# A change to a kernel

A Trainium2 kernel in raw Bass. Each change is traced through the code before it is run; then its result is given, and at the end why.

## The inputs

From the reference program:

~~~python
kernel_name = 'mk_flamingo_gated_d1_seqx_r4_30bc59'
~~~

The reference program's inputs, by name, type and shape:

~~~text
x: float32 [32, 112, 512]
ctx_2048: float32 [32, 375, 512]
mask_BxS2_bk0: bool [32, 375]
g_xattn: float32 [1]
g_ffn: float32 [1]
L0_ffn_Wg: float32 [512, 8]
L0_ffn_W: float32 [8, 512, 512]
L0_ffn_b: float32 [8, 512]
~~~

## The kernel

This version passes the check below. Parts that the changes do not touch are left out, as marked.

~~~python
from contextlib import ExitStack
import concourse.bass as bass
from concourse import mybir
F32 = mybir.dt.float32
F32R = mybir.dt.float32r
BF16 = mybir.dt.bfloat16
I32 = mybir.dt.int32
U32 = mybir.dt.uint32
U8 = mybir.dt.uint8
ALU = mybir.AluOpType
ACT = mybir.ActivationFunctionType
AX = mybir.AxisListType
P = 128
EPS = 1e-5
MASKED = -float(2**104)
TURN = 4
class Stage:
    def __init__(self, eng, name, shift):
        self.eng, self.reg = eng, eng.alloc_register(name)
        eng.reg_mov(self.reg, TURN + shift + 1)
    def number(self, j):
        return j.at + 1 if j.turn is None else self.eng.snap(self.reg)
    def begin(self, j):
        if j.turn is not None:
            self.eng.reg_add(self.reg, self.reg, 1)
class Count:
    def __init__(self, at, turn=None):
        self.at, self.turn = at, turn
    def plus(self, n):
        return Count(self.at + n, self.turn)
    def times(self, factor, more=0):
        if self.turn is None:
            return factor * self.at + more
        return self.turn * (factor * TURN) + (factor * self.at + more)
    def rounds(self, slots):
        if self.turn is None:
            return self.at // slots
        return self.turn * (TURN // slots) + self.at // slots
    def slot(self, slots):
        return self.at % slots
    def at_least(self, n):
        least = self.at if self.turn is None else TURN + self.at
        assert self.turn is None or least >= n
        return least >= n
    def within(self, n):
        return self.turn is not None or 0 <= self.at < n
def loop_end(last):
    return (last - 4) // TURN * TURN
def run(eng, first, last, body, loop_from=TURN):
    loop_to = loop_end(last)
    for n in range(first, loop_from):
        body(Count(n))
    with eng.Fori(loop_from // TURN, loop_to // TURN) as turn:
        for at in range(TURN):
            body(Count(at, turn))
    for n in range(loop_to, last):
        body(Count(n))
def build(nc, x, ctx, mask, g_attn, g_ffn, w_gate, w_exp, b_exp, out):
    B, S, D = x.shape
    M = ctx.shape[1]
    E = w_gate.shape[1]
    N = B * S
    KC = D // P
    MC = 3
    MP = M // MC
    SCALE = 1.0 / float(D) ** 0.5
    REGION = 4096
    TILES = (N + E * (P - 1)) // P
    TAIL = loop_end(B + 2)
    SNAP = TAIL - 2
    EARLY = -(-(SNAP * S - E * (P - 1)) // P) // TURN * TURN
    NO_TOKEN = N
    LIST = E * REGION + P
    FILL = 64
    assert M == MC * MP and MP <= P and REGION >= N + P and B % TURN == 0 and S < P
    assert TAIL + TURN == B and 2 * TURN < EARLY < TILES
    x_rows = x.rearrange("b s d -> (b s) d")
    mid = nc.dram_tensor("mid_rows", (N + 1, D), F32, kind="Internal").ap()
    mask_rows = nc.dram_tensor("mask_rows", (B, M), BF16, kind="Internal").ap()
    lst = nc.dram_tensor("token_list", (LIST, 4), F32, kind="Internal").ap()
    with ExitStack() as stack:
        def sb(name, shape, dt=F32):
            return stack.enter_context(nc.sbuf_tensor(name, shape, dt))
        def ps(name):
            return stack.enter_context(nc.psum_tensor(name, [P, 512], F32))
        def sem(name):
            return stack.enter_context(nc.semaphore(name))
        ident = sb("ident", [P, P])
        ones = sb("ones", [P, P])
        ones_bf = sb("ones_bf", [P, P], BF16)
        before = sb("before", [P, P], BF16)
# ... lines 92 to 102 left out
        w_raw = sb("w_raw", [P, 2, D])
        w_hi = sb("w_hi", [P, E * KC * D], F32R)
        w_lo = sb("w_lo", [P, E * KC * D], F32R)
        wg_sb = sb("wg_sb", [P, KC, E])
        b_part = [sb(f"b_part{i}", [E * KC, P], BF16) for i in range(3)]
        b_rows = sb("b_rows", [3 * E, D], BF16)
        mask_u8 = sb("mask_u8", [B, M], U8)
# ... lines 110 to 116 left out
        x_sb = sb("x_sb", [S, 4, D])
        ctx_sb = sb("ctx_sb", [P, 4, MC, D])
        xn = sb("xn", [S, D])
        xnT = sb("xnT", [P, KC, S])
        ctxT = sb("ctxT", [P, KC, M])
        pr = sb("pr", [S, M])
        prT = sb("prT", [MP, MC, S])
        x2 = sb("x2", [S, D])
        xn2 = sb("xn2", [S, D])
        b_raw, b_rest = xn2[0:E * KC, 0:P], [xn2[0:E * KC, (i + 1) * P:(i + 2) * P] for i in range(2)]
        xn2T = sb("xn2T", [P, KC, S])
        st1 = sb("st1", [S, 2, 6])
        mv1 = sb("mv1", [S, 2, 2])
# ... lines 130 to 179 left out
        read_ps = ps("read_ps")
        prob_ps = ps("prob_ps")
        xT_ps = ps("xT_ps")
        small_ps = ps("small_ps")
        lg_ps = small_ps[0:S, P:P + E]
        rank_ps = small_ps[0:S, P + E:P + 2 * E]
        valid_ps = small_ps[:, 256:256 + B]
        count_ps = prob_ps[0:1, MC * S:MC * S + E]
        row_ps = ctx_ps
        y_ps = score_ps
# ... lines 190 to 204 left out
        set_dve, any_ok, valid_mm, th_ok, gv_ok = (sem(n) for n in ("set_dve", "any_ok", "valid_mm", "th_ok", "gv_ok"))
        st1_ok, mv1_ok, ve1_ok, rs1_ok, nm1_ok, xn_ok = (
            sem(n) for n in ("st1_ok", "mv1_ok", "ve1_ok", "rs1_ok", "nm1_ok", "xn_ok"))
        xnT_mm, xnT_ok = sem("xnT_mm"), sem("xnT_ok")
        ctxT_mm = sem("ctxT_mm")
        ctxT_act, ctxT_dve = sem("ctxT_act"), sem("ctxT_dve")
        score_mm, max_ok, nbias_ok, pr_ok = sem("score_mm"), sem("max_ok"), sem("nbias_ok"), sem("pr_ok")
        prT_mm, prT_ok, read_mm = sem("prT_mm"), sem("prT_ok"), sem("read_mm")
        rinv_ok, rscale_ok, x2_ok = sem("rinv_ok"), sem("rscale_ok"), sem("x2_ok")
        st2_ok, mv2_ok, ve2_ok, rs2_ok, nm2_ok, xn2_ok, id_ok = (
            sem(n) for n in ("st2_ok", "mv2_ok", "ve2_ok", "rs2_ok", "nm2_ok", "xn2_ok", "id_ok"))
        xn2T_mm, xn2T_ok, lg_mm = sem("xn2T_mm"), sem("xn2T_ok"), sem("lg_mm")
        lmax_ok, lsh_ok, lsum_ok, key_ok, kmax_ok, hot_ok = (
            sem(n) for n in ("lmax_ok", "lsh_ok", "lsum_ok", "key_ok", "kmax_ok", "hot_ok"))
        linv_ok, scale_ok, rank_mm, acc_ok, posm_ok, posf_ok, pos_ok = (
            sem(n) for n in ("linv_ok", "scale_ok", "rank_mm", "acc_ok", "posm_ok", "posf_ok", "pos_ok"))
        count_mm, map_step, map_ok = sem("count_mm"), sem("map_step"), sem("map_ok")
        rnT_hi_ok = sem("rnT_hi_ok")
        take_ok, put_ok, rn_ok, rnT_mm, rnT_ok, y_mm, y_ok = (
            sem(n) for n in ("take_ok", "put_ok", "rn_ok", "rnT_mm", "rnT_ok", "y_mm", "y_ok"))
        CONSTS = 16
        block = stack.enter_context(nc.Block())
        @block.sync
        def _(sp):
            def load(j):
                sp.dma_start(x_sb[:, j.slot(4), :], x_rows[bass.ds(j.times(S), S), :]).then_inc(x_ld[j.slot(4)], 16)
                sp.dma_start(ctx_sb[0:MP, j.slot(4), :, :],
                             ctx[bass.ds(j.times(1), 1), :, :].rearrange("o (c p) d -> p (o c) d", c=MC)
                             ).then_inc(ctx_ld[j.slot(4)], 16)
            def load_mask(j):
                sp.dma_start(mask_row[:, j.slot(4), :], mask_rows[bass.ds(j.times(1), 1), :]
                             ).then_inc(mask_in[j.slot(4)], 16)
            def load_w(w):
                sp.dma_start(w_raw[:, w.slot(2), :], w_exp[bass.ds(w.times(P), P), :]).then_inc(w_ld[w.slot(2)], 16)
# ... lines 239 to 246 left out
            for j in range(4):
                load_mask(Count(j))
            sp.dma_start(wg_sb[:, :, :], w_gate.rearrange("(k p) e -> p k e", p=P)).then_inc(wg_ld, 16)
            sp.dma_start(b_raw, b_exp.rearrange("e (c f) -> (e c) f", f=P)).then_inc(b_ld, 16)
            load(Count(2))
# ... lines 252 to 260 left out
            sp.dma_start(mid[N:N + 1, :].rearrange("o (k p) -> o k p", p=P),
                         zeros[:, :].rearrange("o (k p) -> o k p", k=1).to_broadcast([1, KC, P])).then_inc(zero_st, 16)
            for i in range(3):
                sp.wait_ge(b_ok, (1, 3, 5)[i])
                sp.dma_start(b_rows[i * E:(i + 1) * E, :].rearrange("e (k p) -> e k p", p=P), b_part[i][:, :]
                             ).then_inc(b_mv, 16)
            def batch(i):
                if i.plus(2).within(B):
                    sp.wait_ge(w_lo_ok, i.times(1, 1))
                    load_w(i.plus(2))
                sp.wait_ge(x2_ok, i.times(1, 1))
                sp.dma_start(mid[bass.ds(i.times(S), S), :], x2[:, :]).then_inc(mid_st[i.slot(2)], 16)
                if i.plus(4).within(B):
                    load(i.plus(4))
                    load_mask(i.plus(4))
            run(sp, 0, B - 2, batch)
            def load_list(t):
                base = sp.value_load(tile_base[0:1, bass.ds(t.times(1), 1)], min_val=0, max_val=LIST - P)
                if t.at_least(4):
                    sp.wait_ge(take_ok, t.times(1, -3))
                sp.dma_start(li[:, bass.ds(t.times(1), 1), :].rearrange("p o c -> p (o c)"), lst[bass.ds(base, P), :]
                             ).then_inc(list_ld[t.slot(4)], 16)
# ... lines 283 to 300 left out
        def _(pool):
            pool.memset(ident[:, :], 0.0).then_inc(const, 1)
            pool.memset(ones_bf[:, :], 1.0).then_inc(const, 1)
            pool.memset(ones[:, :], 1.0).then_inc(const, 1)
# ... lines 305 to 307 left out
            pool.wait_ge(const, 6)
            pool.affine_select(out=ident[:, :], in_=ident[:, :], compare_op=ALU.not_equal, fill=1.0, base=0,
                               pattern=[[-1, P]], channel_multiplier=1).then_inc(const, 1)
            filing = Stage(pool, "filing", -2)
            gathering = Stage(pool, "gathering", 4)
            scattering = Stage(pool, "scattering", 0)
            def split(w):
                pool.tensor_tensor(w_lo[:, bass.ds(w.times(D), D)], w_raw[:, w.slot(2), :],
                                   w_hi[:, bass.ds(w.times(D), D)].bitcast(F32), ALU.subtract).then_inc(w_lo_ok, 1)
            def spread(j, mv, ve, rstd, shift, mv_ok, ve_ok, rs_ok, nm_ok, w=None):
                pool.wait_ge(mv_ok, j.times(1, 1))
                pool.tensor_tensor(ve[:, 0:1], mv[:, 1:2], eps[0:S, :], ALU.add).then_inc(ve_ok, 1)
                pool.tensor_tensor(ve[:, 1:2], mv[:, 0:1], minus[0:S, :], ALU.mult).then_inc(ve_ok, 1)
                pool.wait_ge(ve_ok, j.times(2, 2))
                pool.tensor_tensor(rstd, ve[:, 0:1], half[0:S, :], ALU.pow).then_inc(rs_ok, 1)
                if w is not None:
                    pool.wait_ge(w_ld[w.slot(2)], w.rounds(2) * 16 + 16)
                    pool.wait_ge(w_hi_ok, w.times(1, 1))
                pool.wait_ge(rs_ok, j.times(1, 1))
                pool.tensor_tensor(shift, ve[:, 1:2], rstd, ALU.mult).then_inc(nm_ok, 1)
            def stats1(j):
                a = j.slot(2)
                if j.at_least(2):
                    pool.wait_ge(xn_ok, j.times(1, -1))
                spread(j, mv1[:, a, :], ve1[:, a, :], ln1[:, a, 0:1], ln1[:, a, 1:2], mv1_ok, ve1_ok, rs1_ok, nm1_ok)
            def name(j):
                b = j.slot(4)
                if j.at_least(4):
                    pool.wait_ge(list_st[b], j.rounds(4) * 16)
                pool.tensor_copy(pay[:, b, 0:1], token_ids[0:S, bass.ds(j.times(1), 1)]).then_inc(id_ok, 1)
            def stats2(j):
                a, b = j.slot(2), j.slot(4)
                w = j.plus(1)
                spread(j, mv2[:, a, :], ve2[:, a, :], pay[:, b, 2:3], pay[:, b, 3:4], mv2_ok, ve2_ok, rs2_ok, nm2_ok,
                       w if w.within(B) else None)
                if w.within(B):
                    split(w)
            def file(j):
                now = filing.number(j)
                pool.wait_ge(pos_ok, now)
                pool.wait_ge(scale_ok, now)
                filing.begin(j)
                pool.indirect_dma_start(lst, bass.IndirectOffsetOnAxis(pos[:, j.slot(4):j.slot(4) + 1], 0),
                                        pay[:, j.slot(4), :], None).then_inc(list_st[j.slot(4)], 16)
# ... lines 352 to 379 left out
            def batch(i):
# ... lines 381 to 386 left out
                if i.plus(2).within(B):
                    stats1(i.plus(2))
                if i.turn is None and i.at == B + 1:
                    tile(Count(1))
                if i.plus(-2).within(B):
                    if i.plus(-2).at == 0 and i.turn is None:
                        pool.wait_ge(fill_st, 32)
                    file(i.plus(-2))
                if i.within(B):
                    name(i)
            def gather(t):
# ... lines 398 to 401 left out
                elif t.at == 0:
                    for s in range(2):
                        pool.wait_ge(mid_st[s], 16 * (SNAP // 2))
                if not t.at_least(4):
                    pool.wait_ge(read_mm, B - 3 + t.at)
                pool.wait_ge(take_ok, now)
                gathering.begin(t)
                source = mid[0:SNAP * S, :] if t.turn is None and t.at < 2 * TURN else mid
                pool.indirect_dma_start(rows[:, b, :], None, source,
                                        bass.IndirectOffsetOnAxis(take[:, b:b + 1], 0)).then_inc(row_ld[b], 16)
            def scatter(t):
                b = t.slot(4)
                now = scattering.number(t)
                pool.wait_ge(put_ok, now)
                pool.wait_ge(y_ok, now)
                scattering.begin(t)
                pool.indirect_dma_start(out, bass.IndirectOffsetOnAxis(put[:, b:b + 1], 0), res[:, b, :], None,
                                        bounds_check=N - 1, oob_is_err=False).then_inc(out_st[b], 16)
            def tile(i):
                if i.plus(4).within(TILES):
                    gather(i.plus(4))
                if i.within(TILES):
                    scatter(i)
            def batch_and_tiles(i):
                batch(i)
                at = i.at if i.turn is None else 0
                if at == B - 2:
                    tile(Count(-4))
                if at == B - 1:
                    tile(Count(-3))
                    tile(Count(-2))
                if at == B:
                    tile(Count(-1))
                    tile(Count(0))
            run(pool, -2, B + 2, batch_and_tiles)
            pool.wait_ge(zero_st, 16)
            for s in range(2):
                pool.wait_ge(mid_st[s], 16 * (B // 2))
            run(pool, 2, TILES, tile)
        @block.scalar
        def _(act):
            act.wait_ge(gate_ld, 32)
            act.activation(gate_th[:, :], gate_in[:, :], ACT.Tanh).then_inc(th_ok, 1)
            def ctx_part(j, k):
                act.wait_ge(ctxT_mm, j.times(4, k + 1))
                if k == 0 and j.at_least(1):
                    act.wait_ge(score_mm, j.times(1))
                act.activation(ctxT[:, k, :], ctx_ps[k % 2][:, 0:M], ACT.Copy).then_inc(ctxT_act, 1)
            def tile(t):
                act.wait_ge(rnT_mm, t.times(1, 1))
                if t.at_least(2):
                    act.wait_ge(y_mm, t.times(1, -1))
                act.activation(rnT_hi[:, t.slot(2), :], row_ps[t.slot(2)][:, :], ACT.Copy).then_inc(rnT_hi_ok, 1)
            def batch(i):
                j = i.plus(-2)
                w = i
                if i.turn is None and i.at >= B:
                    tile(Count(0 if i.at == B else 2))
                if w.within(B):
                    act.wait_ge(w_ld[w.slot(2)], w.rounds(2) * 16 + 16)
                if j.within(B):
                    act.wait_ge(lsh_ok, j.times(1, 1))
                    act.activation(lexp[:, :], lsh[:, j.slot(2), :], ACT.Exp,
                                   accum_out=lsum[:, j.slot(2):j.slot(2) + 1]).then_inc(lsum_ok, 1)
                if w.within(B):
                    act.activation(w_hi[:, bass.ds(w.times(D), D)], w_raw[:, w.slot(2), :], ACT.Copy).then_inc(w_hi_ok, 1)
                j = i.plus(2)
                if j.within(B):
                    ctx_part(j, 0)
                if i.turn is None and i.at == B:
                    tile(Count(1))
                j = i.plus(-1)
                if j.within(B):
                    act.wait_ge(xn2T_mm, j.times(1, 1))
                    if j.at_least(1):
                        act.wait_ge(lg_mm, j.times(1))
                    act.activation(xn2T[:, :, :].rearrange("p k s -> p (k s)"), xT_ps[:, 0:KC * S], ACT.Copy
                                   ).then_inc(xn2T_ok, 1)
                j = i.plus(2)
                if j.within(B):
                    ctx_part(j, 2)
                    ctx_part(j, 3)
                j = i.plus(1)
                if j.within(B):
                    a = j.slot(2)
                    act.wait_ge(nbias_ok, j.times(1, 1))
                    if j.at_least(1):
                        act.wait_ge(prT_mm, j.times(1))
                    if j.at_least(2):
                        act.wait_ge(rinv_ok, j.times(1, -1))
                    act.activation(pr[:, :], score_ps[a][0:S, 0:M], ACT.Exp, bias=nbias[:, a:a + 1], scale=SCALE,
                                   accum_out=psum_row[:, a:a + 1]).then_inc(pr_ok, 1)
                j = i.plus(2)
                if j.within(B):
                    act.wait_ge(xnT_mm, j.times(1, 1))
                    if j.at_least(1):
                        act.wait_ge(score_mm, j.times(1))
                    act.activation(xnT[:, :, :].rearrange("p k s -> p (k s)"), xT_ps[:, 0:KC * S],
                                   ACT.Copy).then_inc(xnT_ok, 1)
            run(act, -2, B + 2, batch)
            run(act, 3, TILES, tile)
        @block.vector
        def _(dve):
            dve.wait_ge(mask_ld, 16)
            dve.tensor_scalar(mask_add[:, :], mask_u8[:, :], -1.0, -MASKED, ALU.add, ALU.mult).then_inc(mask_ok, 1)
            dve.tensor_reduce(any_valid[:, :], mask_u8[:, :], AX.X, ALU.max).then_inc(mask_ok, 1)
            aggregating1 = Stage(dve, "aggregating1", 2)
            aggregating2 = Stage(dve, "aggregating2", -1)
            def stats1(j):
                a = j.slot(2)
                dve.wait_ge(x_ld[j.slot(4)], j.rounds(4) * 16 + 16)
                dve.bn_stats(st1[:, a, :], x_sb[:, j.slot(4), :]).then_inc(st1_ok, 1)
            def aggregate1(j):
                a = j.slot(2)
                now = aggregating1.number(j)
                if j.at_least(2):
                    dve.wait_ge(nm1_ok, j.times(1, -1))
                dve.wait_ge(st1_ok, now)
                aggregating1.begin(j)
                dve.bn_aggr(mv1[:, a, :], st1[:, a, :]).then_inc(mv1_ok, 1)
            def apply1(j):
                a = j.slot(2)
                dve.wait_ge(nm1_ok, j.times(1, 1))
                if j.at_least(1):
                    dve.wait_ge(xnT_mm, j.times(1))
                dve.tensor_scalar(xn[:, :], x_sb[:, j.slot(4), :], ln1[:, a, 0:1], ln1[:, a, 1:2],
                                  ALU.mult, ALU.add).then_inc(xn_ok, 1)
            def apply2(j):
                a, b = j.slot(2), j.slot(4)
                dve.wait_ge(nm2_ok, j.times(1, 1))
                if j.at_least(1):
                    dve.wait_ge(xn2T_mm, j.times(1))
                dve.tensor_scalar(xn2[:, :], x2[:, :], pay[:, b, 2:3], pay[:, b, 3:4],
                                  ALU.mult, ALU.add).then_inc(xn2_ok, 1)
            def set_up():
                dve.wait_ge(mask_ok, 2)
                dve.wait_ge(const, 11)
                dve.tensor_scalar(any_diag[:, :], ident[0:B, 0:B], any_valid[:, :], None, ALU.mult).then_inc(any_ok, 1)
                dve.wait_ge(b_ld, 16)
                dve.tensor_copy(b_part[0][:, :], b_raw).then_inc(b_ok, 1)
# ... lines 542 to 554 left out
            def residual(j):
                a = j.slot(2)
                if j.at_least(1):
                    before = j.plus(-1)
                    dve.wait_ge(mid_st[before.slot(2)], before.rounds(2) * 16 + 16)
                dve.wait_ge(rscale_ok, j.times(1, 1))
                dve.wait_ge(read_mm, j.times(1, 1))
                dve.scalar_tensor_tensor(x2[:, :], read_ps[0:S, :], rscale[:, a:a + 1], x_sb[:, j.slot(4), :],
                                         ALU.mult, ALU.add).then_inc(x2_ok, 1)
            def stats2(j):
                dve.wait_ge(x2_ok, j.times(1, 1))
                dve.bn_stats(st2[:, j.slot(2), :], x2[:, :]).then_inc(st2_ok, 1)
            def aggregate2(j):
                now = aggregating2.number(j)
                if j.at_least(2):
                    dve.wait_ge(nm2_ok, j.times(1, -1))
                dve.wait_ge(st2_ok, now)
                aggregating2.begin(j)
                dve.bn_aggr(mv2[:, j.slot(2), :], st2[:, j.slot(2), :]).then_inc(mv2_ok, 1)
            def choose(j, part):
                a = j.slot(2)
                if part == 0:
                    dve.wait_ge(lg_mm, j.times(1, 1))
                    dve.tensor_reduce(lmax[:, :], lg_ps, AX.X, ALU.max).then_inc(lmax_ok, 1)
                elif part == 1:
                    dve.wait_ge(lmax_ok, j.times(1, 1))
                    if j.at_least(2):
                        dve.wait_ge(lsum_ok, j.times(1, -1))
                    dve.tensor_scalar(lsh[:, a, :], lg_ps, lmax[:, :], None, ALU.subtract).then_inc(lsh_ok, 1)
                elif part == 2:
                    dve.wait_ge(lsh_ok, j.times(1, 1))
                    dve.scalar_tensor_tensor(key[:, :], lsh[:, a, :], 0.0, rev[0:S, :], ALU.is_ge, ALU.mult
                                             ).then_inc(key_ok, 1)
                elif part == 3:
                    dve.wait_ge(key_ok, j.times(1, 1))
                    dve.tensor_reduce(kmax[:, :], key[:, :], AX.X, ALU.max).then_inc(kmax_ok, 1)
                else:
                    dve.wait_ge(kmax_ok, j.times(1, 1))
                    dve.tensor_scalar(hot[:, a, :], key[:, :], kmax[:, :], None, ALU.is_equal).then_inc(hot_ok, 1)
            def place(j):
                a, b = j.slot(2), j.slot(4)
                dve.wait_ge(rank_mm, j.times(1, 1))
                dve.tensor_tensor(posm[:, :], rank_ps, hot[:, a, :], ALU.mult).then_inc(posm_ok, 1)
                dve.tensor_tensor(acc[0:S, :], acc[0:S, :], hot[:, a, :], ALU.add).then_inc(acc_ok, 1)
                dve.wait_ge(lsum_ok, j.times(1, 1))
                dve.reciprocal(linv[:, :], lsum[:, a:a + 1]).then_inc(linv_ok, 1)
                dve.wait_ge(posm_ok, j.times(1, 1))
                dve.tensor_reduce(pos_f[:, :], posm[:, :], AX.X, ALU.add).then_inc(posf_ok, 1)
                dve.wait_ge(id_ok, j.times(1, 1))
# ... lines 604 to 606 left out
                dve.wait_ge(posf_ok, j.times(1, 1))
                dve.tensor_copy(pos[:, b:b + 1], pos_f[:, :]).then_inc(pos_ok, 1)
            def take_rows(t):
                dve.wait_ge(list_ld[t.slot(4)], t.rounds(4) * 16 + 16)
                if t.at_least(4):
                    dve.wait_ge(row_ld[t.slot(4)], t.rounds(4) * 16)
                dve.tensor_copy(take[:, t.slot(4):t.slot(4) + 1],
                                li[:, bass.ds(t.times(1), 1), 0:1].rearrange("p o c -> p (o c)")).then_inc(take_ok, 1)
            def tile(i):
                t = i.plus(4)
                if t.within(TILES):
                    take_rows(t)
                t = i.plus(1)
                if t.within(TILES):
                    dve.wait_ge(rnT_mm, t.times(1, 1))
                    if t.at_least(2):
                        dve.wait_ge(y_mm, t.times(1, -1))
                    dve.wait_ge(rnT_hi_ok, t.times(1, 1))
                    dve.tensor_tensor(rnT_lo[:, t.slot(2), :], row_ps[t.slot(2)][:, :],
                                      rnT_hi[:, t.slot(2), :].bitcast(F32), ALU.subtract).then_inc(rnT_ok, 1)
                t = i.plus(2)
                if t.within(TILES):
                    dve.wait_ge(row_ld[t.slot(4)], t.rounds(4) * 16 + 16)
                    if t.at_least(2):
                        dve.wait_ge(rnT_mm, t.times(1, -1))
                    dve.tensor_scalar(rn[:, t.slot(2), :], rows[:, t.slot(4), :],
                                      li[:, bass.ds(t.times(1), 1), 2:3].rearrange("p o c -> p (o c)"),
                                      li[:, bass.ds(t.times(1), 1), 3:4].rearrange("p o c -> p (o c)"),
                                      ALU.mult, ALU.add).then_inc(rn_ok, 1)
                t = i
                if t.within(TILES):
                    b = t.slot(4)
                    if t.at_least(4):
                        dve.wait_ge(out_st[b], t.rounds(4) * 16)
                    dve.tensor_copy(put[:, b:b + 1], li[:, bass.ds(t.times(1), 1), 0:1].rearrange("p o c -> p (o c)")
                                    ).then_inc(put_ok, 1)
                    dve.wait_ge(y_mm, t.times(1, 1))
                    dve.scalar_tensor_tensor(res[:, b, :], y_ps[t.slot(2)][:, :],
                                             li[:, bass.ds(t.times(1), 1), 1:2].rearrange("p o c -> p (o c)"),
                                             rows[:, b, :], ALU.mult, ALU.add).then_inc(y_ok, 1)
            steps = [0]
            def step(ins):
                steps[0] += 1
                ins.then_inc(map_step, 1)
                dve.wait_ge(map_step, steps[0])
            def make_map(late, part):
                tiles = TILES - EARLY if late else EARLY
                first = EARLY if late else 0
                if part == 1:
                    dve.wait_ge(count_mm, late + 1)
                    step(dve.tensor_scalar(cnt_i[:, :], count_ps, float(P - 1) if late else 0.0, None, ALU.add))
                    step(dve.tensor_scalar(til_i[:, :], cnt_i[:, :], 7, None, ALU.arith_shift_right))
                    step(dve.tensor_copy(til[:, :], til_i[:, :]))
                    step(dve.tensor_tensor(jump[:, :], done[:, 1:E + 1], til[:, :], ALU.subtract))
                    step(dve.tensor_tensor(left[:, :], til[:, :], done[:, 0:E], ALU.subtract))
                elif part == 2:
                    step(dve.tensor_scalar(jump[:, :], jump[:, :], float(P), float(REGION), ALU.mult, ALU.add))
                    step(dve.tensor_tensor(cum3[:, :, :], upto[:, :, :], left[:, :].rearrange("o (f e) -> o f e", f=1).to_broadcast([1, E, E]), ALU.mult))
                    step(dve.tensor_reduce(cum[:, :], cum3[:, :, :], AX.X, ALU.add))
                    step(dve.tensor_tensor(past[:, 0:tiles, :], tile_no[:, 0:tiles, :],
                                           cum[:, :].rearrange("o (f e) -> o f e", f=1).to_broadcast([1, tiles, E]), ALU.is_ge))
                    step(dve.tensor_reduce(t_exp[:, 0:tiles], past[:, 0:tiles, :], AX.X, ALU.add))
                else:
                    step(dve.tensor_tensor(past_jump[:, 0:tiles, :], past[:, 0:tiles, :],
                                           jump[:, :].rearrange("o (f e) -> o f e", f=1).to_broadcast([1, tiles, E]), ALU.mult))
                    step(dve.tensor_reduce(t_jump[:, 0:tiles], past_jump[:, 0:tiles, :], AX.X, ALU.add))
                    step(dve.tensor_scalar(first_row[:, :], done[:, 0:1], float(P), None, ALU.mult))
                    step(dve.scalar_tensor_tensor(t_base[:, 0:tiles], tile_row[:, 0:tiles], first_row[:, :],
                                                  t_jump[:, 0:tiles], ALU.add, ALU.add))
                    dve.tensor_scalar(tile_base[:, first:first + tiles], t_base[:, 0:tiles], float(E * REGION), None,
                                      ALU.min).then_inc(map_ok, 1)
                    dve.tensor_scalar(tile_expert[:, first:first + tiles], t_exp[:, 0:tiles], float(E - 1), None,
                                      ALU.min).then_inc(map_ok, 1)
                    if not late:
                        step(dve.tensor_scalar(cum_cut[:, 1:E + 1], cum[:, :], float(EARLY), None, ALU.min))
                        step(dve.tensor_tensor(done[:, 0:E], cum_cut[:, 1:E + 1], cum_cut[:, 0:E], ALU.subtract))
            def batch_and_tiles(i):
                at = i.at if i.turn is None else 0
                batch(i)
                if at == TAIL:
                    make_map(0, 1)
                    make_map(0, 2)
                if at == TAIL + 1:
                    make_map(0, 3)
                if at == B - 2:
                    tile(Count(-4))
                if at == B - 1:
                    dve.wait_ge(w_lo_ok, B)
                    tile(Count(-3))
                    tile(Count(-2))
                if at == B:
                    tile(Count(0))
            def batch(i):
                read, gated, soon = i.plus(-1), i.plus(-2), i.plus(2)
                if read.within(B):
                    residual(read)
                if i.turn is None and i.at == B:
                    tile(Count(-1))
                if gated.within(B):
                    choose(gated, 0)
                if read.within(B):
                    stats2(read)
                if gated.within(B):
                    choose(gated, 1)
                if read.within(B):
                    aggregate2(read)
                if gated.within(B):
                    choose(gated, 2)
                    choose(gated, 3)
                if soon.within(B):
                    stats1(soon)
                if gated.within(B):
                    choose(gated, 4)
                if soon.within(B):
                    aggregate1(soon)
                j = i
                if j.within(B):
                    dve.wait_ge(prT_mm, j.times(1, 1))
                    if j.at_least(1):
                        dve.wait_ge(read_mm, j.times(1))
                    dve.tensor_copy(prT[:, :, :].rearrange("p c s -> p (c s)"), prob_ps[0:MP, 0:MC * S]
                                    ).then_inc(prT_ok, 1)
                if read.within(B):
                    apply2(read)
                j = i.plus(2)
                if j.within(B):
                    dve.wait_ge(ctxT_mm, j.times(4, 2))
                    if j.at_least(1):
                        dve.wait_ge(score_mm, j.times(1))
                    dve.tensor_copy(ctxT[:, 1, :], ctx_ps[1][:, 0:M]).then_inc(ctxT_dve, 1)
                if i.turn is None and i.at == B + 1:
                    tile(Count(1))
                if gated.within(B):
                    place(gated)
                if soon.within(B):
                    apply1(soon)
                j = i.plus(1)
                if j.within(B):
                    a = j.slot(2)
                    dve.wait_ge(score_mm, j.times(1, 1))
                    dve.tensor_reduce(nmax[:, a:a + 1], score_ps[a][0:S, 0:M], AX.X, ALU.max, negate=True
                                      ).then_inc(max_ok, 1)
                    dve.wait_ge(max_ok, j.times(1, 1))
                    if j.at_least(2):
                        dve.wait_ge(pr_ok, j.times(1, -1))
                    dve.tensor_scalar(nbias[:, a:a + 1], nmax[:, a:a + 1], SCALE, None, ALU.mult).then_inc(nbias_ok, 1)
                if i.turn is None and i.at == -1:
                    set_up()
                j = i
                if j.within(B):
                    a = j.slot(2)
                    dve.wait_ge(pr_ok, j.times(1, 1))
                    dve.reciprocal(rinv[:, a:a + 1], psum_row[:, a:a + 1]).then_inc(rinv_ok, 1)
                    dve.wait_ge(rinv_ok, j.times(1, 1))
                    dve.tensor_tensor(rscale[:, a:a + 1], rinv[:, a:a + 1], gv[0:S, bass.ds(j.times(1), 1)], ALU.mult
                                      ).then_inc(rscale_ok, 1)
            run(dve, -2, B + 2, batch_and_tiles)
            for n in range(2, 2 * TURN):
                tile(Count(n))
                if n < 5:
                    make_map(1, n - 1)
            run(dve, 2 * TURN, TILES, tile, loop_from=2 * TURN)
        @block.tensor
        def _(pe):
            def ctx_turn(j, k):
                if k == 0:
                    pe.wait_ge(ctx_ld[j.slot(4)], j.rounds(4) * 16 + 16)
                if k == 0 and j.at_least(1):
                    pe.wait_ge(ctxT_act, j.times(3, -1))
                if k == 1 and j.at_least(1):
                    pe.wait_ge(ctxT_act, j.times(3))
                if k == 2:
                    pe.wait_ge(ctxT_act, j.times(3, 1))
                if k == 3:
                    pe.wait_ge(ctxT_dve, j.times(1, 1))
                for c in range(MC):
                    last = pe.transpose(ctx_ps[k % 2][:, c * MP:(c + 1) * MP],
                                        ctx_sb[0:MP, j.slot(4), c, k * P:(k + 1) * P], ident[0:MP, 0:MP])
                last.then_inc(ctxT_mm, 1)
            def x_turn(j):
                pe.wait_ge(xn_ok, j.times(1, 1))
                if j.turn is not None or j.at - 2 >= 1:
                    pe.wait_ge(xn2T_ok, j.times(1, -2))
                for k in range(KC):
                    last = pe.transpose(xT_ps[:, k * S:(k + 1) * S], xn[:, k * P:(k + 1) * P],
                                        ident[0:S, 0:S])
                last.then_inc(xnT_mm, 1)
            def x2_turn(j):
                pe.wait_ge(xn2_ok, j.times(1, 1))
                pe.wait_ge(xnT_ok, j.times(1, 3) if j.turn is not None else min(j.at + 3, B))
                for k in range(KC):
                    last = pe.transpose(xT_ps[:, k * S:(k + 1) * S], xn2[:, k * P:(k + 1) * P],
                                        ident[0:S, 0:S])
                last.then_inc(xn2T_mm, 1)
            def scores(j):
                a = j.slot(2)
                pe.wait_ge(xnT_ok, j.times(1, 1))
                pe.wait_ge(ctxT_act, j.times(3, 3))
                pe.wait_ge(ctxT_dve, j.times(1, 1))
                if j.at_least(2):
                    pe.wait_ge(pr_ok, j.times(1, -1))
                for k in range(KC):
                    pe.matmul(score_ps[a][0:S, 0:M], xnT[:, k, :], ctxT[:, k, :], start=(k == 0), stop=False)
                pe.wait_ge(mask_in[j.slot(4)], j.rounds(4) * 16 + 16)
                pe.matmul(score_ps[a][0:S, 0:M], ones_bf[0:1, 0:S], mask_row[0:1, j.slot(4), :],
                          start=False, stop=True).then_inc(score_mm, 1)
            def ranks(j):
                a = j.slot(2)
                pe.wait_ge(hot_ok, j.times(1, 1))
                pe.wait_ge(acc_ok, j.times(1, 1))
                pe.matmul(rank_ps, ones_bf[:, 0:S], acc[:, :], start=True, stop=False)
                pe.matmul(rank_ps, before[0:S, 0:S], hot[:, a, :], start=False, stop=True).then_inc(rank_mm, 1)
            def read_out(j, c):
                a = j.slot(2)
                if c == 0:
                    pe.wait_ge(prT_ok, j.times(1, 1))
                    if j.at_least(1):
                        pe.wait_ge(x2_ok, j.times(1))
                last = pe.matmul(read_ps[0:S, :], prT[:, c, :], ctx_sb[0:MP, j.slot(4), c, :],
                                 start=(c == 0), stop=(c == MC - 1))
                if c == MC - 1:
                    last.then_inc(read_mm, 1)
            def tile(i):
                if i.turn is None and i.at == 0:
                    pe.wait_ge(map_ok, 2)
                if i.within(TILES):
                    expert = pe.value_load(tile_expert[0:1, bass.ds(i.times(1), 1)], min_val=0, max_val=E - 1)
                t = i.plus(1)
                if t.within(TILES):
                    a = t.slot(2)
                    pe.wait_ge(rn_ok, t.times(1, 1))
                    if t.at_least(2):
                        pe.wait_ge(rnT_ok, t.times(1, -1))
                    for k in range(KC):
                        last = pe.transpose(row_ps[a][:, k * P:(k + 1) * P], rn[:, a, k * P:(k + 1) * P], ident[:, :])
                    last.then_inc(rnT_mm, 1)
                t = i
                if t.within(TILES):
                    a = t.slot(2)
                    pe.wait_ge(rnT_ok, t.times(1, 1))
                    if t.at_least(2):
                        pe.wait_ge(y_ok, t.times(1, -1))
                    for k in range(KC):
                        chunk = bass.ds(expert * (KC * D) + k * D, D)
                        hi, lo = rnT_hi[:, a, k * P:(k + 1) * P], rnT_lo[:, a, k * P:(k + 1) * P]
                        pe.matmul(y_ps[a][:, :], hi, w_hi[:, chunk], start=(k == 0), stop=False)
                        pe.matmul(y_ps[a][:, :], lo, w_hi[:, chunk], start=False, stop=False)
                        pe.matmul(y_ps[a][:, :], hi, w_lo[:, chunk], start=False, stop=False)
                    pe.matmul(y_ps[a][:, :], b_pick[:, bass.ds(expert, 1), :].rearrange("q o p -> q (o p)"), b_rows[:, :],
                              start=False, stop=True).then_inc(y_mm, 1)
            def count():
                pe.matmul(count_ps, ones_bf[0:S, 0:1], acc[0:S, :], start=True, stop=True).then_inc(count_mm, 1)
            def batch(i):
                if i.turn is None and i.at == B:
                    pe.wait_ge(w_lo_ok, B)
                    pe.wait_ge(pick_ok, 4)
                    pe.wait_ge(b_mv, 48)
                    tile(Count(0))
                if i.turn is None and i.at == B + 1:
                    tile(Count(1))
                scored, now, turned, gated = i.plus(1), i, i.plus(2), i.plus(-1)
                if scored.within(B):
                    scores(scored)
                if now.within(B):
                    pe.wait_ge(pr_ok, now.times(1, 1))
                    if now.at_least(1):
                        pe.wait_ge(prT_ok, now.times(1))
                    if i.turn is None and i.at == TAIL:
                        pe.wait_ge(acc_ok, SNAP + 1)
                        count()
                    if i.turn is None and i.at == TAIL + 1:
                        pe.wait_ge(map_step, 1)
                    for c in range(MC):
                        last = pe.transpose(prob_ps[0:MP, c * S:(c + 1) * S], pr[:, c * MP:(c + 1) * MP],
                                            ident[0:S, 0:S])
                    last.then_inc(prT_mm, 1)
                if turned.within(B):
                    ctx_turn(turned, 0)
                    ctx_turn(turned, 1)
                if i.plus(-2).within(B):
                    ranks(i.plus(-2))
                if now.within(B):
                    read_out(now, 0)
                if gated.within(B):
                    x2_turn(gated)
                if turned.within(B):
                    ctx_turn(turned, 2)
                    ctx_turn(turned, 3)
                if now.within(B):
                    read_out(now, 1)
                if gated.within(B):
                    pe.wait_ge(xn2T_ok, gated.times(1, 1))
                    if gated.at_least(1):
                        pe.wait_ge(posm_ok, gated.times(1))
                    for k in range(KC):
                        last = pe.matmul(lg_ps, xn2T[:, k, :], wg_sb[:, k, :], start=(k == 0), stop=(k == KC - 1))
                    last.then_inc(lg_mm, 1)
                if turned.within(B):
                    x_turn(turned)
                if now.within(B):
                    read_out(now, 2)
                if i.turn is None and i.at == B - 1:
                    tile(Count(-1))
            pe.wait_ge(const, 7)
            for n in range(-2, 0):
                batch(Count(n))
            pe.wait_ge(any_ok, 1)
            pe.matmul(valid_ps, ones[0:B, :], any_diag[:, :], start=True, stop=True).then_inc(valid_mm, 1)
            pe.wait_ge(const, CONSTS - 3)
            pe.wait_ge(wg_ld, 16)
            pe.wait_ge(gv_ok, 1)
            run(pe, 0, B + 2, batch)
            tile(Count(2))
            pe.wait_ge(acc_ok, B + 1)
            count()
            for t in range(3, 2 * TURN):
                tile(Count(t))
            pe.wait_ge(map_ok, 4)
            run(pe, 2 * TURN, TILES, tile, loop_from=2 * TURN)
_INS = ["x", "ctx_2048", "mask_BxS2_bk0", "g_xattn", "g_ffn", "L0_ffn_Wg", "L0_ffn_W", "L0_ffn_b"]
def kernel(**inputs):
    import numpy as _np
    import concourse.bacc as _bacc
    from concourse import mybir as _mybir
    from concourse.bass_utils import run_bass_kernel_spmd as _run
    nc = _bacc.Bacc("TRN2", target_bir_lowering=False, num_devices=1)
    arrays, args = {}, []
    for name in _INS:
        a = _np.ascontiguousarray(inputs[name])
        if name == "L0_ffn_W":
            a = a.reshape(-1, a.shape[-1])
        arrays[f"in_{name}"] = a
        args.append(nc.dram_tensor(f"in_{name}", a.shape, _mybir.dt.from_np(a.dtype), kind="ExternalInput").ap())
    b, s, d = inputs["x"].shape
    out = nc.dram_tensor("out_rows", (b * s, d), _mybir.dt.float32, kind="ExternalOutput").ap()
    build(nc, *args, out)
    r = _run(nc, [arrays], core_ids=[0])
    return r.results[0]["out_rows"].reshape(b, s, d)
~~~

## The check

Each version is built for the chip and then run in the instruction-level simulator with its race detector on. The run must end, and the outputs must be finite and agree with the reference within bounds. A version can fail by a data race, a semaphore race, a deadlock, NaN or inf, wrong values, a read of memory that it has not written, or a refusal by the build. The simulator fills memory that was never written with NaN and refuses most reads of bytes that still belong to an earlier tile. The race detector takes semaphore waits and drains, with what follows from them, as order. Queue order serves between TensorE's matmuls and transposes, except in the row-tile case below; on another engine it does not order a compute instruction's write after an earlier compute instruction's read, whatever the distance. It also counts as data races, when nothing orders them, two engines on one PSUM bank and 32-partition quadrant, reads included; two matmuls from different row tiles of one tiling mode into one bank and quadrant; and two Pool instructions in which different Q7 cores both read or both write the same 16 partitions, the cores being counted from each operand's start partition. A wait on an engine's compute instruction covers its earlier compute instructions. Most reads of SBUF or PSUM bytes last written under another tensor's name are refused, padding included.

## Change 1, to the kernel above

~~~diff
--- before.py
+++ after.py
@@ -465,6 +465,13 @@
                                    accum_out=lsum[:, j.slot(2):j.slot(2) + 1]).then_inc(lsum_ok, 1)
                 if w.within(B):
                     act.activation(w_hi[:, bass.ds(w.times(D), D)], w_raw[:, w.slot(2), :], ACT.Copy).then_inc(w_hi_ok, 1)
+                j = i
+                if j.within(B):
+                    act.wait_ge(prT_mm, j.times(1, 1))
+                    if j.at_least(1):
+                        act.wait_ge(read_mm, j.times(1))
+                    act.activation(prT[:, :, :].rearrange("p c s -> p (c s)"), prob_ps[0:MP, 0:MC * S], ACT.Copy
+                                   ).then_inc(prT_ok, 1)
                 j = i.plus(2)
                 if j.within(B):
                     ctx_part(j, 0)
@@ -654,6 +661,7 @@
                 first = EARLY if late else 0
                 if part == 1:
                     dve.wait_ge(count_mm, late + 1)
+                    dve.wait_ge(prT_ok, B if late else TAIL + 1)
                     step(dve.tensor_scalar(cnt_i[:, :], count_ps, float(P - 1) if late else 0.0, None, ALU.add))
                     step(dve.tensor_scalar(til_i[:, :], cnt_i[:, :], 7, None, ALU.arith_shift_right))
                     step(dve.tensor_copy(til[:, :], til_i[:, :]))
@@ -719,13 +727,6 @@
                     choose(gated, 4)
                 if soon.within(B):
                     aggregate1(soon)
-                j = i
-                if j.within(B):
-                    dve.wait_ge(prT_mm, j.times(1, 1))
-                    if j.at_least(1):
-                        dve.wait_ge(read_mm, j.times(1))
-                    dve.tensor_copy(prT[:, :, :].rearrange("p c s -> p (c s)"), prob_ps[0:MP, 0:MC * S]
-                                    ).then_inc(prT_ok, 1)
                 if read.within(B):
                     apply2(read)
                 j = i.plus(2)
@@ -783,14 +784,23 @@
                     last = pe.transpose(ctx_ps[k % 2][:, c * MP:(c + 1) * MP],
                                         ctx_sb[0:MP, j.slot(4), c, k * P:(k + 1) * P], ident[0:MP, 0:MP])
                 last.then_inc(ctxT_mm, 1)
-            def x_turn(j):
-                pe.wait_ge(xn_ok, j.times(1, 1))
-                if j.turn is not None or j.at - 2 >= 1:
-                    pe.wait_ge(xn2T_ok, j.times(1, -2))
+            def x_turn_and_gate(j, gated):
+                if gated.within(B):
+                    pe.wait_ge(xn2T_ok, gated.times(1, 1))
+                    if gated.at_least(1):
+                        pe.wait_ge(posm_ok, gated.times(1))
+                if j.within(B):
+                    pe.wait_ge(xn_ok, j.times(1, 1))
                 for k in range(KC):
-                    last = pe.transpose(xT_ps[:, k * S:(k + 1) * S], xn[:, k * P:(k + 1) * P],
-                                        ident[0:S, 0:S])
-                last.then_inc(xnT_mm, 1)
+                    if gated.within(B):
+                        gate = pe.matmul(lg_ps, xn2T[:, k, :], wg_sb[:, k, :], start=(k == 0), stop=(k == KC - 1))
+                    if j.within(B):
+                        turn = pe.transpose(xT_ps[:, k * S:(k + 1) * S], xn[:, k * P:(k + 1) * P],
+                                            ident[0:S, 0:S])
+                if gated.within(B):
+                    gate.then_inc(lg_mm, 1)
+                if j.within(B):
+                    turn.then_inc(xnT_mm, 1)
             def x2_turn(j):
                 pe.wait_ge(xn2_ok, j.times(1, 1))
                 pe.wait_ge(xnT_ok, j.times(1, 3) if j.turn is not None else min(j.at + 3, B))
@@ -894,15 +904,7 @@
                     ctx_turn(turned, 3)
                 if now.within(B):
                     read_out(now, 1)
-                if gated.within(B):
-                    pe.wait_ge(xn2T_ok, gated.times(1, 1))
-                    if gated.at_least(1):
-                        pe.wait_ge(posm_ok, gated.times(1))
-                    for k in range(KC):
-                        last = pe.matmul(lg_ps, xn2T[:, k, :], wg_sb[:, k, :], start=(k == 0), stop=(k == KC - 1))
-                    last.then_inc(lg_mm, 1)
-                if turned.within(B):
-                    x_turn(turned)
+                x_turn_and_gate(turned, gated)
                 if now.within(B):
                     read_out(now, 2)
                 if i.turn is None and i.at == B - 1:
~~~

### Trace

1. Hunks in order.
 - ACT `batch`: adds, between the `w_hi` copy and `ctx_part(i+2, 0)`, a copy of `prob_ps[0:MP, 0:MC * S]` into `prT`, waiting `prT_mm` and `read_mm`, incrementing `prT_ok`.
 - `make_map` part 1: DVE now also waits `prT_ok` at B (late) or TAIL+1 (early) before reading `count_ps`, which lies in bank `prob_ps`.
 - DVE `batch`: drops its copy into `prT` with its two waits.
 - PE: `x_turn` becomes `x_turn_and_gate(j, gated)`. Gate matmuls (`lg_ps`, bank `small_ps`) alternate with transposes into `xT_ps`. The wait `xn2T_ok, j.times(1, -2)` goes.
 - PE `batch`: the separate gate block and `x_turn` call become one call.

2. New ACT instruction, legality. The source is fp32 PSUM, the destination fp32 SBUF, both [MP, MC*S] from partition 0. The PSUM page of the Trainium skill lets ScalarE read PSUM, and ACT already makes the same kind of copy for `xnT`. `prob_ps` is written by PE's transposes into `prob_ps[0:MP, c*S:(c+1)*S]` for each c, so all columns read are written. Legal.

3. Order around `prT` and `prob_ps`, trips i=0, 1, a loop trip, B-1.
 - i=0: ACT waits `prT_mm` 1. PE batch(0) transposes after `pr_ok` 1, which ACT gave in batch(-1) (j=0). ACT writes `prT`, `prT_ok`=1; `read_out(0, 0)` waits 1.
 - i=1: PE waits `prT_ok` 1 before overwriting `prob_ps`, so ACT's read is over. ACT waits `read_mm` 1, the last matmul of `read_out(0, 2)`, so PE's reads of `prT` are over.
 - Turn 2, at 3 (i=11): waits `prT_mm` 12, `read_mm` 11; `prT_ok` goes to 12.
 - i=B-1: `prT_ok` reaches B. At i=B, `j.within(B)` is false.
 Only ACT increments `prT_ok` now; no second producer remains. The counts match the former ones.

4. Can the new ACT waits close a cycle? ACT batch(i) needs `prT_mm` i+1.
 - PE must finish batch(i-1), then `scores(i+1)`: `xnT_ok` i+2 and `ctxT_act` 3i+6 come from ACT batch(i-1); `ctxT_dve` i+2 from DVE batch(i-1); `pr_ok` i from ACT batch(i-2).
 - Then PE needs `pr_ok` i+1 (ACT batch(i-1)) and `prT_ok` i (ACT batch(i-1)). All precede.
 - Finishing PE batch(i-1) needs `xn_ok` i+2 from DVE batch(i-1) `apply1`, which needs `lsum_ok` i-2 and Pool's `nm1_ok`. ACT gave `lsum_ok` i-2 at the head of batch(i-1).
 - Pool's split waits `w_hi_ok`; ACT issues `w_hi` of index i before the new copy in batch(i), so Pool is not held by it.
 Part of Pool's `batch` is left out, so its exact stage order is not visible; no printed wait runs from the new copy back to its own inputs. No cycle among the printed lines.

5. Can DVE be held wrongly by the removed copy? DVE batch(i) no longer needs `prT_mm`. What orders did that wait carry? `residual(i-1)` waits `rscale_ok` i, incremented by DVE's last instruction of batch(i-1). That covers earlier DVE reads of `x2`, `lmax`, `key` and the like, so DVE's write-after-read inside these buffers does not rest on the removed lines. `apply2` has its own `nm2_ok` and `xn2T_mm` waits; the `ctxT` copy has `ctxT_mm` and `score_mm`; `apply1` has `nm1_ok` and `xnT_mm`. `nmax` waits `score_mm`. Each keeps its own guard.

6. The `prob_ps` bank shared with `count_ps`: do ACT, DVE and PE ever meet there? The PSUM page of the Trainium skill counts two engines' accesses to one bank and quadrant as a collision, reads included.
 - Early: in PE batch(TAIL), after `prT_ok` TAIL, `count()` writes; then the TAIL transposes write; ACT's copy waits `prT_mm` TAIL+1; DVE's first step waits `prT_ok` TAIL+1. So PE write, ACT read, DVE read in sequence.
 - Next PE write is at TAIL+1, after `pe.wait_ge(map_step, 1)`, which is the completion of the only step reading `count_ps`. The next ACT read follows that PE write.
 - Late: `count()` on PE follows `read_out(B-1, 0)`, which waited `prT_ok` B. DVE waits `count_mm` 2 and `prT_ok` B. Nothing touches the bank after.
 Without the added wait ACT and DVE could overlap; `dve.wait_ge(prT_ok, B if late else TAIL + 1)` closes both.

7. Does the early wait deadlock? TAIL = B-4, so i=TAIL and TAIL+1 fall in the peeled tail. DVE finishes batch(TAIL), then waits for ACT batch(TAIL)'s copy. That copy needs `lsh_ok` TAIL-1 (DVE batch(TAIL), already issued), `prT_mm` TAIL+1 and `read_mm` TAIL, neither of which needs `map_step`. PE holds at TAIL+1 until step 1. The value TAIL+1 is reached before that hold, so it proceeds.

8. The merged PE routine: is the dropped `xn2T_ok` wait replaced? With j=i+2 and gated=i-1, the old value is j-2 = i and the gate's is gated+1 = i. The old condition `j.at - 2 >= 1` is i >= 1, the same as gated >= 0. In the loop both are always present. The wait stands before the k loop, so before any write of `xT_ps`.
 - i=-1 (j=1) and i=0 (j=2) have no such wait: `xT_ps` was last read by ACT for `xnT(0)` or `xnT(1)`. `scores(0)` waits `xnT_ok` 1 in batch(-1) and `scores(1)` waits 2 in batch(0), earlier on PE. Safe.
 - i=B-2..B: only the gate runs; i=B+1: neither, and the loop is empty with no `then_inc`. The names `gate` and `turn` are always bound where used.

9. Accumulation. Gate matmuls start at k=0 in `small_ps`; the transposes go to `xT_ps`, another bank, so their flags cannot clear the gate group's bits (zero region is one bank, as the PSUM page of the Trainium skill states). `ranks(i-2)` ended its group earlier on PE. Operand ranges are unchanged, all from partition 0 with S or full K; the gate matmul contracts over 128 rows and the transpose over S, but they write different banks, so no row-tile pair shares one.

10. `small_ps` against DVE: the gate waits `posm_ok` i-1, set by `place(i-2)` after reading `rank_ps`; DVE's `lg_ps` reads for i-2 ended before `hot_ok` i-1, which `ranks` waited. Waits are unchanged and moved ahead of the same matmuls.

11. Does the gate now wait too much? It also waits `xn_ok` i+3, from `apply1(i+2)` in DVE batch(i). DVE batch(i) consumes only `lg_mm` i-1, produced in PE batch(i-1), and ACT batch(i) waits `lg_mm` i-1 likewise. No one needs `lg_mm` i before `apply1(i+2)`. So the added dependency is not circular.

12. Increments: `gate.then_inc(lg_mm, 1)` is attached to the last gate matmul's own instruction though a transpose was emitted after it. It still covers all gate matmuls, which complete in program order on TensorE. `turn.then_inc` rides the last transpose. One increment each per batch, as before.

13. Weighing: the riskiest new access is ACT's read of `prob_ps` beside DVE's read of `count_ps` in the same bank. The line `dve.wait_ge(prT_ok, B if late else TAIL + 1)` together with `pe.wait_ge(map_step, 1)` closes it. No race, cycle or wrong count was found in the printed lines; the remaining doubt is the unseen part of Pool's `batch` and unseen aliases. The forecast is a pass.

Verdict before the run: it passes the check (chance of passing: 88 in 100).

### Result

The version passed the check.

## Why change 1 passed

A near version failed with a data race:

~~~text
PsumBankConflict: PSUM bank conflict (core 0): DVE READ(prob_ps) and the earlier Activation READ(prob_ps) both use PSUM bank 5, partitions 0-31, and nothing orders them: the earlier instruction is Activation instruction #262 and engine DVE is only synchronized with Activation instructions through #261.
Prior Instruction I-1658 : ACT Activation wait:S[read_mm]>=28 out=[dt.float32@prT_set:[[336, 125], [1, 336]]] in=[dt.float32@prob_ps_set:[[512, 125], [1, 336]], 0, 1, 0] func=ActivationFunctionType.Copy  update:S[prT_ok]++1
[cut]
~~~

From that version to this one:

~~~diff
--- before.py
+++ after.py
@@ -662,4 +662,5 @@
                 if part == 1:
                     dve.wait_ge(count_mm, late + 1)
+                    dve.wait_ge(prT_ok, B if late else TAIL + 1)
                     step(dve.tensor_scalar(cnt_i[:, :], count_ps, float(P - 1) if late else 0.0, None, ALU.add))
                     step(dve.tensor_scalar(til_i[:, :], cnt_i[:, :], 7, None, ALU.arith_shift_right))
~~~

The weak place is PSUM bank 5, where `count_ps` is a slice of `prob_ps`. While DVE made the `prT` copy itself, both reads ran on DVE. The change moves the copy to ACT, so two engines now read that bank. The rule, stated by the PSUM skill page and enforced by the message, is that two engines must not use one bank and quadrant unordered, reads included.

The early count is the exposed one. The message's `read_mm` wait of 28 is the copy for batch 28, which is TAIL (B is 32). PE issues `count()` after `prT_ok` 28, then the transposes; ACT copies after `prT_mm` 29. DVE's `count_mm` wait reaches only to before those transposes, so it orders nothing against that copy: "DVE is only synchronized with Activation instructions through #261", while the copy is #262.

`dve.wait_ge(prT_ok, B if late else TAIL + 1)` waits for 29, the copy's own increment. `pe.wait_ge(map_step, 1)` then holds the next PE write until DVE has read. ACT's copy needs nothing later from DVE, so the wait does not hang. The failing near version differs in this one line.

On a chip. No chip run of this version is shown, and a pass in the simulator leaves that open.

The trace in hindsight. The forecast was right. Step 6 decided it: it found ACT and DVE on one bank and named the closing wait, and step 7 showed that the wait cannot hang.

One overreach in step 6: "closes both". Only the early half needs the line. Late, PE reaches the second `count()` after `read_out(B-1, 0)` waited `prT_ok` 32, so `count_mm` 2 already orders the copy, as step 6's own bullet implies. Dropping the late half alone is not run.

Step 4 left Pool's partly omitted `batch` open, and step 13 added unseen aliases; the pass settles both for the simulator.

To carry over. When a PSUM read moves to another engine, list every slice of that bank and check that each remaining reader is ordered with the moved read itself, for instance by a wait on it or on work that had waited for it, not only after an earlier producer.
